# A change to a kernel

A Trainium2 kernel in raw Bass. Each change is traced through the code before it is run; then its result is given, and at the end why.

## The inputs

From the reference program:

~~~python
kernel_name = 'mk_vit_tower_postln_d1_tok_img1024_r4_b4d672'
~~~

The reference program's inputs, by name, type and shape:

~~~text
x: float32 [128, 3, 84, 84]
L0_tok_pixel_masks: float32 [4, 1, 168, 168]
L0_tok_conv_w: float32 [256, 3, 14, 14]
L0_tok_class_emb: float32 [256]
L0_tok_la_ln_q_g: float32 [256]
L0_tok_la_ln_q_b: float32 [256]
L0_tok_la_wq: float32 [256, 256]
L0_tok_la_ln_kv_g: float32 [256]
L0_tok_la_ln_kv_b: float32 [256]
L0_tok_la_wkv: float32 [256, 512]
L0_tok_la_proj_w: float32 [256, 256]
L0_tok_la_proj_b: float32 [256]
L0_tok_ga_ln_q_g: float32 [256]
L0_tok_ga_ln_q_b: float32 [256]
L0_tok_ga_wq: float32 [256, 256]
L0_tok_ga_ln_kv_g: float32 [256]
L0_tok_ga_ln_kv_b: float32 [256]
L0_tok_ga_wkv: float32 [256, 512]
L0_tok_ga_proj_w: float32 [256, 256]
L0_tok_ga_proj_b: float32 [256]
L0_tok_mod_w: float32 [256, 256]
L0_tok_mod_b: float32 [256]
L0_attn_Wq: float32 [256, 256]
L0_attn_bq: float32 [256]
L0_attn_Wk: float32 [256, 256]
L0_attn_bk: float32 [256]
L0_attn_Wv: float32 [256, 256]
L0_attn_bv: float32 [256]
L0_attn_rel_emb: float32 [16, 1023]
L0_ffn_W1: float32 [8, 256, 1024]
L0_ffn_b1: float32 [8, 1024]
L0_ffn_W2: float32 [8, 1024, 256]
L0_ffn_b2: float32 [8, 256]
L0_ffn_Wg: float32 [256, 8]
L0_ffn_bg: float32 [8]
~~~

## The kernel

This version passes the check below. Parts that the changes do not touch are left out, as marked.

~~~python
from contextlib import ExitStack
import concourse.bass as bass
from concourse import mybir
ALU = mybir.AluOpType
ACT = mybir.ActivationFunctionType
F32 = mybir.dt.float32
F32R = mybir.dt.float32r
U32 = mybir.dt.uint32
AX_X = mybir.AxisListType.X
EPS = 1e-5
def build(nc, x, conv_w, class_emb, q_g, q_b, wq, kv_g, kv_b, wkv, proj_w, proj_b, gq_g, gq_b, gwq,
          gkv_g, gkv_b, gwkv, gproj_w, gproj_b, mod_w, mod_b, aWq, abq, aWk, abk, aWv, abv, rel,
          W1, b1, W2, b2, Wg, bg, out):
    B, CIN, IMG, _ = x.shape
    C = conv_w.shape[0]
    PS = conv_w.shape[2]
    P = 128
    KC = C // P
    GRID = IMG // PS
    CS = 3
    NW = (GRID // CS) ** 2
    NP = CS * CS
# ... lines 23 to 25 left out
    T = NW + 1
    H16 = rel.shape[0]
    DK = C // H16
    E, _, HID = W1.shape
    J = HID // P
# ... lines 31 to 33 left out
    K = CL * PS
# ... lines 35 to 37 left out
    CW = C + 2
    GROUPS = [(0, 3), (3, NK)]
    TOK = T * P
    HALF = TOK // 2
    KV_LAG = 2
    CEN_RING = KV_LAG + 1
# ... lines 44 to 49 stand in the diff
        def sb(name, shape, dt=F32):
            return ctx.enter_context(nc.sbuf_tensor(name, shape, dt))
        def sem(name):
            return ctx.enter_context(nc.semaphore(name))
        psum = ctx.enter_context(nc.psum_tensor("psum", [P, 8, 512], F32))
        PATCH_BANK = (0, 1, 2)
        CONV_BANK = (3, 4)
        TURN_BANK = 5
        RESULT_BANK = (6, 7)
        WARM_BANK = 2
        LOW_BANK = (3, 4)
        SUM_BANK = (6, 7, 0, 1, 2)
        XT_BANK = (4, 5, 6)
# ... lines 63 to 80 stand in the diff
        rows_in = sb("rows_in", [E * J + 2 * KC, P])
        cols = sb("cols", [P, E * J + 2 * KC])
        b1_cols = cols[:, 0:E * J].rearrange("p (e j) -> p e j", e=E)
# ... lines 84 to 96 left out
        bn = sb("bn", [P, T, 6])
        mv = sb("mv", [P, T, 2])
        ve = sb("ve", [P, T])
        rs = sb("rs", [P, T])
# ... lines 101 to 108 left out
        def sbt(name, shape, dt=F32):
# ... lines 110 to 144 left out
        def sbs(name, shape, dt=F32):
# ... lines 146 to 160 left out
        w1_hi, w1_lo, w2_hi, w2_lo = [], [], [], []
        for u in range(2):
            for parts, name, shape in ((w1_hi, "w1_hi", [P, KC, HID]), (w1_lo, "w1_lo", [P, KC, HID]),
                                       (w2_hi, "w2_hi", [P, J, C]), (w2_lo, "w2_lo", [P, J, C])):
                parts.append(sb(f"{name}{u}", shape, F32R))
# ... lines 166 to 172 stand in the diff
        g8 = sb("g8", [P, 6, T, E])
        gt = sb("gt", [P, 10, T])
        top_at = sb("top_at", [P, T, E], U32)
        gates = sb("gates", [P, T, E])
        gates_t = sb("gates_t", [T * E, P])
        b2_wide = sb("b2_wide", [T * E, T, C])
        choice = sb("choice", [P, 2, T, E])
        chosen = sb("chosen", [P, T + 1, E])
        later = sb("later", [P, E, E])
        need = sb("need", [P, 6, E])
# ... lines 183 to 194 stand in the diff
        acc = sb("acc", [P, T, C])
        h_f = sb("h_f", [P, 2, TOK])
        h_hi = sb("h_hi", [P, 2, TOK], F32R)
        h_lo = sb("h_lo", [P, 2, TOK], F32R)
        fin = h1
# ... lines 200 to 214 left out
        stored = sem("stored")
# ... lines 216 to 239 left out
        var_done = sem("var_done")
        rstd_done = sem("rstd_done")
# ... lines 242 to 271 left out
        rows_found = sem("rows_found")
# ... lines 273 to 278 left out
        bank_free = sem("bank_free")
        y_stored = sem("y_stored")
        rows_fetched = [sem(f"rows_fetched_{i}") for i in range(T)]
        pool_lo_done = sem("pool_lo_done")
        minus_ident_made = sem("minus_ident_made")
        low_made = sem("low_made")
# ... lines 285 to 294 stand in the diff
        relu_done = sem("relu_done")
        h_hi_done = sem("h_hi_done")
        h_split = sem("h_split")
# ... lines 298 to 303 stand in the diff
        PROJ_STEP = (21, 30, 39, 47)
        RED_STEP = (10, 19, 28, 36)
# ... lines 306 to 321 left out
        STEPS = CLASSO + 6
        def extras(s):
            found = [("query", w) for w in range(NW) if s == NP * w + QUERY]
# ... lines 325 to 349 left out
        def copied(kind, w, part=0):
# ... lines 351 to 353 left out
            return n // CS, ((w % 2) * CS + n % CS) * PS
        VAR_ORDER = [found for s in range(STEPS) for found in
# ... lines 356 to 368 stand in the diff
            if own:
                return eng.tensor_tensor(prod[:, 0:w + 1, :], akv[:, T - 1 - w:T, 0:C],
                                         aq[:, w, :].unsqueeze(1).broadcast_to([P, w + 1, C]), ALU.mult)
            return eng.tensor_tensor(prod[:, w + 1 + a:w + 1 + b, :], aq[:, a:b, :],
                                     akv[:, T - 1 - w, 0:C].unsqueeze(1).broadcast_to([P, b - a, C]), ALU.mult)
        def chunk(h, j):
            return h[:, j % 4 // 2, j % 2 * HALF:j % 2 * HALF + BLOCK]
        def weigh_tokens(eng, i):
            return eng.tensor_tensor(att_prod[:, i].rearrange("p j (h d) -> p j h d", h=H16),
# ... lines 378 to 383 stand in the diff
            rows_of = x.rearrange("b c (r k) x -> r b c (k x)", k=PS)
            def load_lines(hy, r):
                sp.dma_start(lines[:, r].rearrange("p (c k) x -> p c (k x)", c=CIN),
                             rows_of[hy * CS + r]).then_inc(lines_loaded[r], 16)
            def load(dst, src, which):
                sp.dma_start(dst, src).then_inc(which, 16)
# ... lines 390 to 411 left out
            for r in range(CS):
                sp.wait_ge(patches_gathered, NP + CS * r + CS)
# ... lines 414 to 424 left out
            load_row("bg", bg, gate_loaded)
            load_weight(wg_sb[:], Wg, gate_loaded)
# ... lines 427 to 434 stand in the diff
            sp.dma_start(w2_raw[:], W2[DENSE].rearrange("(j p) c -> p j c", p=P)).then_inc(w2_loaded, 16)
            w1_rows = W1.rearrange("e (k p) h -> e p k h", p=P)
            w2_rows = W2.rearrange("e (j p) c -> e p j c", p=P)
            def load_weights(k, e, first=False):
                for n, (raw, rows, loaded) in enumerate(((w1_raw, w1_rows, w1_loaded), (w2_raw, w2_rows, w2_loaded))):
                    if first:
                        sp.wait_ge(low_made, J // 2 * (n + 1))
                    else:
                        sp.wait_ge(w_lo_done, J // 2 * (k - 2) + J // 4 * (n + 1))
                    sp.dma_start(raw[:], rows[bass.ds(e, 1)].rearrange("e p k h -> (e p) k h")).then_inc(loaded, 16)
            load_weights(1, E - 1, first=True)
            sp.wait_ge(b2_cleared, 1)
            for i in range(T):
                sp.dma_start(b2_wide[i * E:(i + 1) * E, i, :], b2).then_inc(b2_loaded, 16)
# ... lines 449 to 453 left out
            def store_outputs(b, u):
                sp.wait_ge(bank_free, b + 3)
                sp.dma_start(y_of_block[bass.ds(b, 1)].rearrange("b p a c -> (b p) a c"), y_block[:, u]
                             ).then_inc(y_stored, 16)
            sp.wait_ge(rows_sent, 16 * 2 * T)
            load_tokens(0, 0)
            sp.wait_ge(table_made, 1)
# ... lines 461 to 464 left out
            loops = sp.value_load(table[0:1, COUNT:COUNT + 1], min_val=1, max_val=PAIRS - 1)
            with sp.Fori(0, loops) as i:
                for u in range(2):
                    e = expert_at(2 * i + 2 + u)
                    sp.wait_ge(x_turned, 2 * i + 1 + u)
# ... lines 470 to 480 stand in the diff
                k, h = divmod(j, J // 2 // KC)
                wide = HID * KC // (J // 2)
                cut = slice(h * wide, (h + 1) * wide)
# ... lines 484 to 487 left out
        def _(act):
            act.wait_ge(conv_mean_made, 1)
            for k in range(NK):
                nc.scalar.activation(conv_hi[0:K, k, 0:C], psum[0:K, k, 0:C], ACT.Identity,
                                     bias=conv_mean[0:K, 1, k:k + 1]).then_inc(conv_hi_done, 1)
            act.wait_ge(cols_turned, 1)
            nc.scalar.activation(cols[:], psum[:, RESULT_BANK[0], 0:E * J + 2 * KC], ACT.Copy).then_inc(cols_copied, 1)
# ... lines 495 to 608 left out
            def block_relu(k, e, j):
                act.wait_ge(hidden_done, J * k + j + 1)
                act.wait_ge(h_split, J * k + j - 3)
                nc.scalar.activation(chunk(h_f, j), psum[:, j % 4, 0:BLOCK], ACT.Relu,
                                     bias=b1_cols[:, bass.ds(e, 1), j]).then_inc(relu_done, 1)
            def split_high(k, u, j):
                raw, hi, _ = piece(j)
# ... lines 616 to 619 left out
                nc.scalar.activation(hi(u), raw, ACT.Copy).then_inc(w_hi_done, 1)
            def pair_exp():
                act.wait_ge(shifted, NW + 4)
                nc.scalar.activation(gt[:, 6], gt[:, 5], ACT.Exp).then_inc(exp_done, 1)
# ... lines 624 to 627 left out
            def copy_outputs(b, u):
                act.wait_ge(hidden_used, J * (b + 2))
# ... lines 630 to 641 stand in the diff
                            tokens_high(b + 1, 1 - u)
                if more:
                    next_e = expert_at(b + 1)
# ... lines 645 to 651 stand in the diff
                split_high(1, 1, j)
            tokens_high(0, 0)
            for j in range(2):
                block_relu(1, E - 1, j)
            act.wait_ge(table_made, 1)
            loops = act.value_load(table[0:1, COUNT:COUNT + 1], min_val=1, max_val=PAIRS - 1)
# ... lines 658 to 665 stand in the diff
                for _ in range(n):
                    nc.tensor.matmul(psum[:, bank, 0:P], ident[:], ident[:], start=True, stop=True)
# ... lines 668 to 670 left out
            for k in range(NK):
                for h in range(KC):
                    last = nc.tensor.transpose(psum[0:K, k, h * P:(h + 1) * P],
                                               conv_raw[:, h, START[k] * PS:START[k] * PS + K], ident[:])
            last.then_inc(conv_w_turned, 1)
# ... lines 676 to 678 left out
            nc.tensor.transpose(psum[:, RESULT_BANK[0], 0:n], rows_in[:], ident[0:n, 0:n]).then_inc(cols_turned, 1)
            def kv_bias_product():
# ... lines 681 to 684 left out
                for k in range(KC):
                    last = nc.tensor.matmul(psum[:, RESULT_BANK[i % 2], :], kvb_wide[:, k, :], wkv_raw[:, k, :],
# ... lines 687 to 894 left out
            def outer(j):
                pe.wait_ge(h_split, j + 1)
                for i in range(T):
# ... lines 898 to 901 left out
                    for m, (h, w) in enumerate(passes):
                        last = nc.tensor.matmul(dst, h, w, start=(j == 0 and m == 0 and i % 2 == 0),
                                                stop=(j == J - 1 and m == 2), skip_group_check=True)
                last.then_inc(hidden_used, 1)
            def turn_tokens(b, u):
                pe.wait_ge(x_loaded[u], 8 * b + 16 - 8 * u)
                for k in range(KC):
                    for a in range(2):
                        last = nc.tensor.transpose(psum[:, GATE_BANK, k * BLOCK + a * P:k * BLOCK + (a + 1) * P],
                                                   x_block[:, u, a, k * P:(k + 1) * P], ident[:])
                last.then_inc(x_turned, 1)
            def block_hidden(b, u, j):
                if j == 0:
                    pe.wait_ge(xb_split, b + 1)
                    pe.wait_ge(w_lo_done, J // 2 * b + J // 4)
                pe.wait_ge(relu_done, J * b + J + j - 3)
                w_u = 1 - u
                cut = slice(j * P, (j + 1) * P)
                passes = [(w, xt) for k in range(KC) for w, xt in
                          ((w1_hi[w_u][:, k, cut], xb_hi[:, u, k, :]), (w1_hi[w_u][:, k, cut], xb_lo[:, u, k, :]),
                           (w1_lo[w_u][:, k, cut], xb_hi[:, u, k, :]))]
                for m, (w, xt) in enumerate(passes):
                    last = nc.tensor.matmul(psum[:, j % 4, 0:BLOCK], w, xt, start=(m == 0), stop=(m == len(passes) - 1))
                last.then_inc(hidden_done, 1)
            def block_outer(b, u, j):
                pe.wait_ge(h_split, J * b + J + j + 1)
                if j == 0:
                    pe.wait_ge(bank_free, b + 1)
                if j in (0, J // 2):
                    pe.wait_ge(w_lo_done, J // 2 * b + (3 if j == 0 else 4))
                w_u = 1 - u
                for a in range(2):
                    cut = slice(a * P, (a + 1) * P)
                    for m, (h, w) in enumerate(((h_hi, w2_hi), (h_hi, w2_lo), (h_lo, w2_hi))):
                        last = nc.tensor.matmul(psum[:, EXPERT_BANK + u, a * C:(a + 1) * C], chunk(h, j)[:, cut],
# ... lines 937 to 947 stand in the diff
                    last = nc.tensor.matmul(psum[:, GATE_BANK, n * E:(T + 1) * E], before[:] if n == 0 else all_ones[:],
                                            chosen[:, 0:T + 1 - n, :].rearrange("p t e -> p (t e)"),
                                            start=(n == 0), stop=(n == T), skip_group_check=True)
                last.then_inc(ranked, 1)
            hidden(0)
            for j in range(1, J):
# ... lines 954 to 957 left out
                if j == 3:
                    pe.wait_ge(gates_done, 1)
                    pe.wait_ge(rows_found, 1)
# ... lines 961 to 963 left out
            turn_tokens(0, 0)
# ... lines 965 to 970 stand in the diff
                    block_outer(b, u, j - 2)
                    if more and j == 5:
# ... lines 973 to 993 stand in the diff
                block(2 * i, 0)
# ... lines 995 to 1000 stand in the diff
            def link(ins):
                chain[0] += 1
                ins.then_inc(pool_chain, 1)
                pool.wait_ge(pool_chain, chain[0])
            link(nc.gpsimd.memset(ident[:], 0.0))
            nc.gpsimd.affine_select(out=ident[:], in_=ident[:], compare_op=ALU.not_equal, fill=1.0, base=0,
                                    pattern=[[-1, P]], channel_multiplier=1).then_inc(ident_made, 1)
            nc.gpsimd.memset(minus_half[:], -0.5)
            pool.wait_ge(ident_made, 1)
            nc.gpsimd.tensor_scalar(minus_ident[:], ident[:], -1.0, None, ALU.mult).then_inc(minus_ident_made, 1)
            link(nc.gpsimd.memset(before[:], 1.0))
            link(nc.gpsimd.affine_select(out=before[:], in_=before[:], compare_op=ALU.is_gt, fill=0.0, base=0,
                                         pattern=[[1, P]], channel_multiplier=-1))
            nc.gpsimd.memset(all_ones[:], 1.0)
            nc.gpsimd.memset(zeros[:], 0.0).then_inc(zeros_made, 1)
            link(nc.gpsimd.iota(spare_i[:], pattern=[[P, T]], base=SPARE, channel_multiplier=1))
# ... lines 1017 to 1022 stand in the diff
            def power(dst, src, done):
                nc.gpsimd.tensor_tensor(dst, src, minus_half[:, 0:src.shape[1]], ALU.pow).then_inc(done, 1)
# ... lines 1025 to 1048 left out
            for s in range(STEPS):
# ... lines 1050 to 1103 left out
                if s == CLASSQ - 1:
                    pool.wait_ge(var_done, VAR_ORDER.index(("class", 0)) + 1)
                    power(rs[:, NW:T], ve[:, NW:T], rstd_done)
            for i in ATT_ORDER:
# ... lines 1108 to 1118 stand in the diff
                nc.gpsimd.tensor_tensor(lo(u), raw, hi(u).bitcast(F32), ALU.subtract).then_inc(pool_lo_done, 1)
            split_low(1, 1, 0)
            pool.wait_ge(rows_found, 1)
            pool.wait_ge(x_cleared, 16)
            for k in range(2):
                for i in range(T):
                    nc.gpsimd.indirect_dma_start(x_rows, bass.IndirectOffsetOnAxis(ap=row_to[:, k, i:i + 1], axis=0),
                                                 h1[:, i, :], None).then_inc(rows_sent, 16)
# ... lines 1127 to 1129 left out
            loops = pool.value_load(table[0:1, COUNT:COUNT + 1], min_val=1, max_val=PAIRS - 1)
            with pool.Fori(0, loops) as i:
# ... lines 1132 to 1151 stand in the diff
            def link(ins):
                chain[0] += 1
                return ins.then_inc(dve_chain, 1)
            def settle():
                dve.wait_ge(dve_chain, chain[0])
# ... lines 1157 to 1199 left out
            def layer_norm_stats(src, i):
                link(V.bn_stats(bn[:, i, :], src))
                settle()
                link(V.bn_aggr(mv[:, i, :], bn[:, i, :]))
                settle()
                V.tensor_scalar(ve[:, i:i + 1], mv[:, i, 1:2], EPS, None, ALU.add).then_inc(var_done, 1)
# ... lines 1206 to 1439 left out
            def weigh(n):
                weigh_tokens(V, ATT_ORDER[n]).then_inc(dve_valued, 1)
            def stats(n):
                i = ATT_ORDER[n]
                dve.wait_ge(values_summed, n + 1)
                layer_norm_stats(psum[:, SUM_BANK[n], 0:C], i)
# ... lines 1446 to 1452 stand in the diff
                dve.wait_ge(xt_copied, n + 1)
                V.tensor_tensor(xt_lo[:, :, i * P:(i + 1) * P],
                                psum[:, XT_BANK[n % 3], 0:C].rearrange("p (k t) -> p k t", k=KC),
                                xt_hi[:, :, i * P:(i + 1) * P].bitcast(F32), ALU.subtract).then_inc(xt_split, 1)
# ... lines 1457 to 1512 left out
            def mark_choices():
                for k in range(2):
                    link(V.tensor_tensor(choice[:, k], iota8[:].unsqueeze(1).broadcast_to(per_token),
                                         gt[:, 3 + k].unsqueeze(2).broadcast_to(per_token), ALU.is_equal))
# ... lines 1517 to 1522 stand in the diff
                                         ALU.mult))
                settle()
                V.tensor_tensor(gates[:], g8[:, 0], g8[:, 5], ALU.add).then_inc(gates_done, 1)
            def find_rows():
# ... lines 1527 to 1551 left out
                link(V.tensor_tensor(placed[:], choice[:], place[:].unsqueeze(1).broadcast_to([P, 2, T, E]), ALU.mult))
# ... lines 1553 to 1558 stand in the diff
                settle()
                link(V.tensor_tensor(found[:, 2], found[:, 0], found[:, 1], ALU.mult))
                link(V.tensor_tensor(found[:, 3], gt[:, 8:10, :], found[:, 1], ALU.mult))
                settle()
                V.tensor_copy(row_from[:], found[:, 2]).then_inc(rows_found, 1)
# ... lines 1564 to 1589 left out
            def split_low(k, u, j):
                if j % 2 == 0:
                    return
                raw, hi, lo = piece(j)
                dve.wait_ge(w_hi_done, J * k + j + 1)
                dve.wait_ge(pool_lo_done, J // 2 * (k - 1) - 1 + (j + 1) // 2)
                V.tensor_tensor(lo(u), raw, hi(u).bitcast(F32), ALU.subtract).then_inc(w_lo_done, 1)
            def first_low(j, after, signal=True):
                raw, hi, lo = piece(j)
# ... lines 1599 to 1603 left out
            def block_split(k, j):
                dve.wait_ge(relu_done, J * k + j + 1)
                dve.wait_ge(hidden_used, J * k + j - 3)
                V.tensor_copy(chunk(h_hi, j), chunk(h_f, j)).then_inc(h_hi_done, 1)
                dve.wait_ge(h_hi_done, J * k + j + 1)
                V.tensor_tensor(chunk(h_lo, j), chunk(h_f, j), chunk(h_hi, j).bitcast(F32), ALU.subtract
                                ).then_inc(h_split, 1)
            def tokens_low(b, u):
                dve.wait_ge(xb_hi_done, b + 1)
                V.tensor_tensor(xb_lo[:, u], psum[:, GATE_BANK, :].rearrange("p (k t) -> p k t", k=KC),
                                xb_hi[:, u].bitcast(F32), ALU.subtract).then_inc(xb_split, 1)
            def add_dense(tiles):
                for i in tiles:
                    V.scalar_tensor_tensor(out=acc[:, i, :],
                                           in0=psum[:, EXPERT_BANK + i // 2, (i % 2) * C:(i % 2 + 1) * C],
# ... lines 1619 to 1627 stand in the diff
                            tokens_low(b + 1, 1 - u)
                    beside(j)
                if more:
# ... lines 1631 to 1646 stand in the diff
            gate_logits()
            gate_probs()
# ... lines 1649 to 1654 stand in the diff
            make_gates()
            split_hidden(2)
            find_sources()
# ... lines 1658 to 1663 stand in the diff
            split_hidden(5)
            first_low(2, 1)
# ... lines 1666 to 1671 left out
            dve.wait_ge(hidden_used, J)
            dve.wait_ge(acc_ready, BANKS)
# ... lines 1674 to 1680 left out
            loops = dve.value_load(table[0:1, COUNT:COUNT + 1], min_val=1, max_val=PAIRS - 1)
            with dve.Fori(0, loops) as i:
                block(2 * i, 0)
# ... lines 1684 to 1711 stand in the diff
    "L0_tok_ga_ln_q_g", "L0_tok_ga_ln_q_b", "L0_tok_ga_wq", "L0_tok_ga_ln_kv_g", "L0_tok_ga_ln_kv_b",
# ... lines 1713 to 1733 left out
~~~

## The check

Each version is built for the chip and then run in the instruction-level simulator with its race detector on. The run must end, and the outputs must be finite and agree with the reference within bounds. A version can fail by a data race, a semaphore race, a deadlock, NaN or inf, wrong values, a read of memory that it has not written, or a refusal by the build. The simulator fills memory that was never written with NaN and refuses most reads of bytes that still belong to an earlier tile. The race detector takes semaphore waits and drains, with what follows from them, as order. Queue order serves between TensorE's matmuls and transposes, except in the row-tile case below; on another engine it does not order a compute instruction's write after an earlier compute instruction's read, whatever the distance. It also counts as data races, when nothing orders them, two engines on one PSUM bank and 32-partition quadrant, reads included; two matmuls from different row tiles of one tiling mode into one bank and quadrant; and two Pool instructions in which different Q7 cores both read or both write the same 16 partitions, the cores being counted from each operand's start partition. A wait on an engine's compute instruction covers its earlier compute instructions. Most reads of SBUF or PSUM bytes last written under another tensor's name are refused, padding included.

## Change 1, to the kernel above

~~~diff
--- before.py
+++ after.py
@@ -44,6 +44,9 @@
     ATT_ORDER = tuple(range(T))
     BLOCK = 2 * P
     MAX_BLOCKS = 2 * T * P // BLOCK + E - 1
+    PAIRS = (MAX_BLOCKS + 1) // 2
+    TAGS = 4
+    ID, GATE, FIRST = C, C + 1, C + 3
     SPARE = MAX_BLOCKS * BLOCK
     BANKS = -(-T // 2)
     with ExitStack() as ctx:
@@ -63,18 +66,22 @@
         HIDDEN_BANK = (0, 2)
         EXPERT_BANK = 4
         GATE_BANK = 7
-        BIAS_BANK = 6
+        TILE_BANK = (6, 7, 4, 0, 1)
         ident = sb("ident", [P, P])
         minus_half = sb("minus_half", [P, 16])
         minus_ident = sb("minus_ident", [P, P], F32R)
         iota8i = sb("iota8i", [P, E], mybir.dt.int32)
         iota8 = sb("iota8", [P, E])
         wg_sb = sb("wg_sb", [P, KC, E])
-        zeros = sb("zeros", [P, C])
+        zeros = sb("zeros", [P, C + TAGS])
         all_ones = sb("all_ones", [P, P])
         before = sb("before", [P, P])
         spare_i = sb("spare_i", [P, T], mybir.dt.int32)
         spare = sb("spare", [P, T])
+        late_i = sb("late_i", [P, PAIRS - 2], mybir.dt.int32)
+        late_no = sb("late_no", [P, 2, PAIRS - 2])
+        slot_i = sb("slot_i", [P, 4], mybir.dt.int32)
+        slot_no = sb("slot_no", [P, 4])
         blocks_i = sb("blocks_i", [1, MAX_BLOCKS], mybir.dt.int32)
         block_no = sb("block_no", [1, MAX_BLOCKS])
         qkv_w = sb("qkv_w", [P, KC, 3 * C])
@@ -166,7 +173,7 @@
         att_prod = sb("att_prod", [P, T, T, C])
         att_s = sb("att_s", [P, 3, T, H16, T])
         att_m = sb("att_m", [P, 3, T, H16])
-        h1 = sb("h1", [P, T, C])
+        h1 = sb("h1", [P, T, C + TAGS])
         xt_f = sb("xt_f", [P, KC, TOK])
         xt_hi = sb("xt_hi", [P, KC, TOK], F32R)
         xt_lo = sb("xt_lo", [P, KC, TOK], F32R)
@@ -183,12 +190,16 @@
         place = sb("place", [P, T, E])
         placed = sb("placed", [P, 2, T, E])
         found = sb("found", [P, 4, 2, T])
+        last_base = sb("last_base", [P, 2])
+        last_row = sb("last_row", [P, 2, 2])
+        row_gate = sb("row_gate", [P, 3, 2, 2])
+        minus_mean = sb("minus_mean", [P, T])
         row_to = sb("row_to", [P, 2, T], U32)
         row_from = sb("row_from", [P, 2, T], U32)
         passed = sb("passed", [1, MAX_BLOCKS, E])
         order = sb("order", [1, 2, MAX_BLOCKS + 1])
         table = sb("table", [1, MAX_BLOCKS + 1], mybir.dt.int32)
-        x_block = sb("x_block", [P, 2, 2, C])
+        x_block = sb("x_block", [P, 2, 2, C + TAGS])
         xb_hi = sb("xb_hi", [P, 2, KC, BLOCK], F32R)
         xb_lo = sb("xb_lo", [P, 2, KC, BLOCK], F32R)
         y_block = sb("y_block", [P, 2, 2, C])
@@ -285,10 +296,19 @@
         low_copied = sem("low_copied")
         dense_added = sem("dense_added")
         table_made = sem("table_made")
+        late_made = sem("late_made")
+        ids_made = sem("ids_made")
+        tagged = sem("tagged")
+        row_gates_made = sem("row_gates_made")
+        one_hot_made = sem("one_hot_made")
+        last_half_done = sem("last_half_done")
+        y_hi_done = sem("y_hi_done")
+        y_split = sem("y_split")
+        acc_done = sem("acc_done")
+        combined = sem("combined")
+        minus_mean_made = sem("minus_mean_made")
         b2_cleared = sem("b2_cleared")
         b2_loaded = sem("b2_loaded")
-        gate_bias_done = sem("gate_bias_done")
-        gate_bias_used = sem("gate_bias_used")
         w_hi_done = sem("w_hi_done")
         w_lo_done = sem("w_lo_done")
         hidden_done = sem("hidden_done")
@@ -298,6 +318,7 @@
         hidden_used = sem("hidden_used")
         acc_ready = sem("acc_ready")
         fin_done = sem("fin_done")
+        fin_done_dve = sem("fin_done_dve")
         dve_chain = sem("dve_chain")
         pool_chain = sem("pool_chain")
         QUERY, SCORE, WEIGH, SUM = 11, 13, 16, 18
@@ -356,13 +377,15 @@
                      [("class", 0)] * (s == CLASSQ - 1)
                      + [("red", w) for w in range(NW) if s == RED_STEP[w]]
                      + [("local", w) for w in range(NW) if s == LOCAL_STEP[w]]]
-        VAR_ORDER += [("attention", i) for i in ATT_ORDER] + ["output", "output_last"]
+        VAR_ORDER += [("attention", i) for i in ATT_ORDER]
+        TAIL_ROOTS = [(0, 1), (1, 2), (2, 3), (3, 4), (4, 5)]
         DENSE = E - 2
         COUNT = MAX_BLOCKS
-        PAIRS = (MAX_BLOCKS + 1) // 2
-        x_rows = nc.dram_tensor("x_rows", [SPARE + TOK, C], F32, kind="Internal").ap()
+        x_rows = nc.dram_tensor("x_rows", [SPARE + TOK, C + TAGS], F32, kind="Internal").ap()
         y_rows = nc.dram_tensor("y_rows", [SPARE, C], F32, kind="Internal").ap()
         POOL_PAIRS = 3
+        DVE_TILES = 2
+        ACT_TILES = 3
         def pairs_step(w):
             return PAIR_STEP[w] if w < NW else CLASSO + 5
         def pair_products(eng, w, own, a, b):
@@ -378,6 +401,14 @@
                                      akv[:, :, C:2 * C].rearrange("p j (h d) -> p j h d", h=H16),
                                      att_s[:, 1, i].rearrange("p h j -> p j h").unsqueeze(3).broadcast_to(
                                          [P, T, H16, DK]), ALU.mult)
+        token_i = att_prod[:, 0, 2:T, :].rearrange("p k c -> p (k c)")[:, 0:TOK].bitcast(mybir.dt.int32)
+        token_no = xt_f.rearrange("p k t -> p (k t)")[:, 0:TOK]
+        def one_hot(u, a):
+            return (xt_hi, xt_lo)[u][:, a, :]
+        def last_y(u, a):
+            return xb_hi[:, u, a, :], xb_lo[:, u, a, :]
+        def tile_sum(i):
+            return psum[:, TILE_BANK[i], 0:C]
         block = ctx.enter_context(nc.Block())
         @block.sync
         def _(sp):
@@ -427,8 +458,8 @@
             load(rel_rows[:], rel[:, 0:2 * T - 1].partition_broadcast(P), rel_loaded)
             sp.wait_ge(zeros_made, 1)
             for scratch, cleared in ((x_rows, x_cleared), (y_rows, y_stored)):
-                n = scratch.shape[0] // P
-                sp.dma_start(scratch.rearrange("(n p) c -> p n c", p=P), zeros[:].unsqueeze(1).broadcast_to([P, n, C])
+                n, width = scratch.shape[0] // P, scratch.shape[1]
+                sp.dma_start(scratch.rearrange("(n p) c -> p n c", p=P), zeros[:, 0:width].unsqueeze(1).broadcast_to([P, n, width])
                              ).then_inc(cleared, 16)
             sp.wait_ge(patches_gathered, NT)
             sp.dma_start(w1_raw[:], W1[DENSE].rearrange("(k p) h -> p k h", p=P)).then_inc(w1_loaded, 16)
@@ -470,11 +501,12 @@
                     load_tokens(2 * i + 2 + u, u)
                     load_weights(2 * i + 3 + u, e)
                     store_outputs(2 * i + u, u)
-            store_outputs(2 * loops, 0)
-            store_outputs(2 * loops + 1, 1)
             for i in range(T):
-                sp.wait_ge(fin_done, i + 1)
-                sp.dma_start(out[:, i, :], fin[:, i, :]).then_inc(stored, 16)
+                if i < ACT_TILES:
+                    sp.wait_ge(fin_done, i + 1)
+                else:
+                    sp.wait_ge(fin_done_dve, i - ACT_TILES + 1)
+                sp.dma_start(out[:, i, :], fin[:, i, 0:C]).then_inc(stored, 16)
             sp.wait_ge(stored, 16 * T)
         def piece(j):
             if j < J // 2:
@@ -630,12 +662,36 @@
                 act.wait_ge(y_stored, 16 * b + 16)
                 nc.scalar.activation(y_block[:, u], psum[:, EXPERT_BANK + u, :].rearrange("p (a c) -> p a c", a=2),
                                      ACT.Copy).then_inc(bank_free, 1)
+            def last_high(b, u):
+                act.wait_ge(row_gates_made, 1)
+                for a in range(2):
+                    if u == 0:
+                        act.wait_ge(hidden_used, J * (b + 2))
+                    else:
+                        act.wait_ge(last_half_done, a + 1)
+                    nc.scalar.activation(last_y(u, a)[0], psum[:, EXPERT_BANK + u, a * C:(a + 1) * C], ACT.Copy,
+                                         scale=row_gate[:, 2, u, a:a + 1]).then_inc(y_hi_done, 1)
+            def last_relu(k, e, j):
+                act.wait_ge(hidden_done, J * k + j + 1)
+                act.wait_ge(hidden_used, J * k + j - 3)
+                act.wait_ge(h_split, J * k + j - 3)
+                for dst, done in ((h_hi, h_hi_done), (h_f, relu_done)):
+                    nc.scalar.activation(chunk(dst, j), psum[:, j % 4, 0:BLOCK], ACT.Relu,
+                                         bias=b1_cols[:, bass.ds(e, 1), j]).then_inc(done, 1)
+            def finish_tile(i):
+                act.wait_ge(minus_mean_made, i + 1)
+                src = acc[:, i, :] if i < DVE_TILES else tile_sum(i)
+                nc.scalar.activation(fin[:, i, 0:C], src, ACT.Identity, bias=minus_mean[:, i:i + 1],
+                                     scale=rs[:, i:i + 1]).then_inc(fin_done, 1)
             def expert_at(b):
                 return act.value_load(table[0:1, bass.ds(b, 1)], min_val=0, max_val=E - 1)
-            def block(b, u, more=True):
+            def block(b, u, more=True, last=False):
                 e = expert_at(b)
                 for j in range(2, J):
-                    block_relu(b + 1, e, j)
+                    if more:
+                        block_relu(b + 1, e, j)
+                    else:
+                        last_relu(b + 1, e, j)
                     if more:
                         split_high(b + 2, u, j - 2)
                         if j == 5:
@@ -645,7 +701,10 @@
                     for j in range(2):
                         block_relu(b + 2, next_e, j)
                         split_high(b + 2, u, J - 2 + j)
-                copy_outputs(b, u)
+                if last:
+                    last_high(b, u)
+                else:
+                    copy_outputs(b, u)
             pair_exp()
             for j in range(J):
                 relu(j)
@@ -658,8 +717,10 @@
             with act.Fori(0, loops) as i:
                 block(2 * i, 0)
                 block(2 * i + 1, 1)
-            block(2 * loops, 0)
-            block(2 * loops + 1, 1, more=False)
+            block(2 * loops, 0, last=True)
+            block(2 * loops + 1, 1, more=False, last=True)
+            for i in range(ACT_TILES):
+                finish_tile(i)
         @block.tensor
         def _(pe):
             def keep_warm(n, bank=WARM_BANK):
@@ -937,11 +998,22 @@
                                                 w[w_u][:, j, :], start=(j == 0 and m == 0 and a == 0),
                                                 stop=(j == J - 1 and m == 2), skip_group_check=True)
                 last.then_inc(hidden_used, 1)
-            def second_bias(tiles):
-                cut = slice(tiles[0], tiles[-1] + 1)
-                nc.tensor.matmul(psum[:, BIAS_BANK, 0:len(tiles) * C], gates_t[:],
-                                 b2_wide[:, cut, :].rearrange("r t c -> r (t c)"),
-                                 start=True, stop=True).then_inc(gate_bias_done, 1)
+            def second_bias(i):
+                nc.tensor.matmul(tile_sum(i), gates_t[:], b2_wide[:, i, :], start=True, stop=False)
+            def add_last(u, a, i, done=False):
+                if i == 0 or u == 0:
+                    pe.wait_ge(one_hot_made, 2 * u + a + 1)
+                hi, lo = last_y(u, a)
+                cut = slice(i * P, (i + 1) * P)
+                pe.wait_ge(y_hi_done, 2 * u + a + 1)
+                nc.tensor.matmul(tile_sum(i), one_hot(u, a)[:, cut], hi, start=False, stop=False)
+                pe.wait_ge(y_split, 2 * u + a + 1)
+                last = nc.tensor.matmul(tile_sum(i), one_hot(u, a)[:, cut], lo, start=False, stop=done)
+                if done:
+                    last.then_inc(combined, 1)
+            def add_acc(i):
+                pe.wait_ge(acc_done, i + 1)
+                nc.tensor.matmul(tile_sum(i), ident[:], acc[:, i, :], start=False, stop=False)
             def rank_tokens():
                 pe.wait_ge(chosen_made, 1)
                 for n in range(T + 1):
@@ -965,6 +1037,19 @@
             outer(J - 1)
             block_hidden(0, 0, 0)
             block_hidden(0, 0, 1)
+            def last_outers(b, u):
+                pe.wait_ge(h_split, J * b + J + J - 1)
+                w_u = 1 - u
+                for a in range(2):
+                    cut = slice(a * P, (a + 1) * P)
+                    for j in range(J - 2, J):
+                        if j == J - 1:
+                            pe.wait_ge(h_split, J * b + J + J)
+                        for m, (h, w) in enumerate(((h_hi, w2_hi), (h_hi, w2_lo), (h_lo, w2_hi))):
+                            last = nc.tensor.matmul(psum[:, EXPERT_BANK + u, a * C:(a + 1) * C], chunk(h, j)[:, cut],
+                                                    w[w_u][:, j, :], start=False, stop=(j == J - 1 and m == 2),
+                                                    skip_group_check=True)
+                    last.then_inc(last_half_done, 1)
             def block(b, u, more=True, beside=lambda j: None):
                 for j in range(2, J):
                     block_hidden(b, u, j)
@@ -973,21 +1058,25 @@
                         pe.wait_ge(xb_split, b + 1)
                         turn_tokens(b + 1, 1 - u)
                     beside(j)
-                for j in range(2):
-                    if more:
-                        block_hidden(b + 1, 1 - u, j)
+                if not more:
+                    last_outers(b, u)
+                for j in range(2 if more else 0):
+                    block_hidden(b + 1, 1 - u, j)
                     block_outer(b, u, J - 2 + j)
             def beside(n):
                 if n == 2:
                     pe.wait_ge(b2_loaded, 16 * T)
                     pe.wait_ge(dense_added, T - 2)
-                    second_bias(range(0, 2))
-                if n == 7:
-                    pe.wait_ge(gate_bias_used, 1)
-                    second_bias(range(2, 4))
+                    second_bias(0)
+                if n == J + 2:
+                    second_bias(1)
                 if n == J + 4:
-                    pe.wait_ge(gate_bias_used, 2)
-                    second_bias(range(4, T))
+                    pe.wait_ge(y_split, 2)
+                    second_bias(2)
+                if n == J + 7:
+                    for i in range(3):
+                        for a in range(2):
+                            add_last(0, a, i)
             pe.wait_ge(table_made, 1)
             loops = pe.value_load(table[0:1, COUNT:COUNT + 1], min_val=1, max_val=PAIRS - 1)
             with pe.Fori(0, loops) as i:
@@ -995,6 +1084,26 @@
                 block(2 * i + 1, 1)
             block(2 * loops, 0, beside=beside)
             block(2 * loops + 1, 1, more=False, beside=lambda j: beside(J + j))
+            pe.wait_ge(relu_done, 16 * loops + 3 * J)
+            second_bias(3)
+            add_last(1, 0, 0)
+            add_last(1, 0, 1)
+            add_last(1, 1, 0, done=True)
+            add_last(1, 1, 1, done=True)
+            add_acc(2)
+            add_last(1, 0, 2)
+            add_last(1, 1, 2, done=True)
+            add_last(0, 0, 3)
+            add_last(0, 1, 3)
+            add_acc(3)
+            add_last(1, 0, 3)
+            add_last(1, 1, 3, done=True)
+            second_bias(4)
+            add_last(0, 0, 4)
+            add_last(0, 1, 4)
+            add_acc(4)
+            add_last(1, 0, 4)
+            add_last(1, 1, 4, done=True)
         @block.gpsimd
         def _(pool):
             chain = [0]
@@ -1017,6 +1126,10 @@
             link(nc.gpsimd.tensor_copy(spare[:], spare_i[:]))
             link(nc.gpsimd.iota(blocks_i[:], pattern=[[1, MAX_BLOCKS]], base=0, channel_multiplier=0))
             link(nc.gpsimd.tensor_copy(block_no[:], blocks_i[:]))
+            link(nc.gpsimd.iota(late_i[:], pattern=[[2, PAIRS - 2]], base=4, channel_multiplier=0))
+            link(nc.gpsimd.tensor_copy(late_no[:, 0], late_i[:]))
+            link(nc.gpsimd.iota(slot_i[:], pattern=[[P, 4]], base=0, channel_multiplier=1))
+            nc.gpsimd.tensor_copy(slot_no[:], slot_i[:]).then_inc(late_made, 1)
             nc.gpsimd.iota(iota8i[:], pattern=[[1, E]], base=0, channel_multiplier=0).then_inc(consts_made, 1)
             pool.wait_ge(consts_made, 1)
             nc.gpsimd.tensor_copy(iota8[:], iota8i[:]).then_inc(consts_made, 1)
@@ -1108,11 +1221,12 @@
                 pool.wait_ge(var_done, VAR_ORDER.index(("attention", i)) + 1)
                 power(rs[:, i:i + 1], ve[:, i:i + 1], rstd_done)
             pool.wait_ge(h1_done, T)
+            link(nc.gpsimd.tensor_copy(h1[:, :, ID], spare[:]))
             nc.gpsimd.memset(chosen[:, T, :], 0.0)
             nc.gpsimd.memset(b2_wide[:], 0.0).then_inc(b2_cleared, 1)
             for b in range(BANKS):
                 cut = slice(2 * b, min(2 * b + 2, T))
-                nc.gpsimd.tensor_copy(acc[:, cut, :], h1[:, cut, :]).then_inc(acc_ready, 1)
+                nc.gpsimd.tensor_copy(acc[:, cut, :], h1[:, cut, 0:C]).then_inc(acc_ready, 1)
             def split_low(k, u, j):
                 raw, hi, lo = piece(j)
                 pool.wait_ge(w_hi_done, J * k + j + 1)
@@ -1132,20 +1246,30 @@
                 for u in range(2):
                     for j in range(0, J, 2):
                         split_low(2 * i + 2 + u, u, j)
-            for j in range(0, J, 2):
-                split_low(2 * loops + 2, 0, j)
-            pool.wait_ge(y_stored, 32 * loops + 48)
-            link(nc.gpsimd.tensor_tensor(ve[:, 0:1], all_ones[:, 0:1], all_ones[:, 0:1], ALU.mult))
-            pool.wait_ge(rows_found, 2)
-            for i in range(T):
+            def fetch_rows(i):
                 for k in range(2):
                     nc.gpsimd.indirect_dma_start(att_prod[:, i, k, :], None, y_rows,
                                                  bass.IndirectOffsetOnAxis(ap=row_from[:, k, i:i + 1], axis=0)
                                                  ).then_inc(rows_fetched[i], 16)
-            pool.wait_ge(var_done, VAR_ORDER.index("output") + 1)
-            power(rs[:, 0:T - 1], ve[:, 0:T - 1], rstd_done)
-            pool.wait_ge(var_done, VAR_ORDER.index("output_last") + 1)
-            power(rs[:, T - 1:T], ve[:, T - 1:T], rstd_done)
+            split_low(2 * loops + 2, 0, 0)
+            split_low(2 * loops + 2, 0, 2)
+            link(nc.gpsimd.iota(token_i, pattern=[[1, TOK]], base=SPARE, channel_multiplier=0))
+            nc.gpsimd.tensor_copy(token_no, token_i).then_inc(ids_made, 1)
+            split_low(2 * loops + 2, 0, 4)
+            pool.wait_ge(rows_found, 2)
+            pool.wait_ge(y_stored, 32 * loops + 16)
+            link(nc.gpsimd.tensor_tensor(ve[:, 0:1], all_ones[:, 0:1], all_ones[:, 0:1], ALU.mult))
+            fetch_rows(0)
+            split_low(2 * loops + 2, 0, J - 2)
+            for i in range(1, T):
+                fetch_rows(i)
+            for n, (a, b) in enumerate(TAIL_ROOTS):
+                pool.wait_ge(var_done, len(VAR_ORDER) + n + 1)
+                power(rs[:, a:b], ve[:, a:b], rstd_done)
+                pool.wait_ge(rstd_done, len(VAR_ORDER) + n + 1)
+                for i in range(a, min(b, ACT_TILES)):
+                    nc.gpsimd.tensor_scalar(minus_mean[:, i:i + 1], mv[:, i, 0:1], -1.0, rs[:, i:i + 1], ALU.mult,
+                                            ALU.mult).then_inc(minus_mean_made, 1)
         @block.vector
         def _(dve):
             chain = [0]
@@ -1446,7 +1570,7 @@
             def normalise(n):
                 i = ATT_ORDER[n]
                 dve.wait_ge(rstd_done, VAR_ORDER.index(("attention", i)) + 1)
-                V.tensor_scalar(h1[:, i, :], psum[:, SUM_BANK[n], 0:C], mv[:, i, 0:1], rs[:, i:i + 1],
+                V.tensor_scalar(h1[:, i, 0:C], psum[:, SUM_BANK[n], 0:C], mv[:, i, 0:1], rs[:, i:i + 1],
                                 ALU.subtract, ALU.mult).then_inc(h1_done, 1)
             def split_tokens(n):
                 i = ATT_ORDER[n]
@@ -1517,6 +1641,17 @@
                 settle()
                 dve.wait_ge(b2_cleared, 1)
                 V.tensor_tensor(chosen[:, 0:T, :], choice[:, 0], choice[:, 1], ALU.add).then_inc(chosen_made, 1)
+            def tag_tokens():
+                V.tensor_copy(h1[:, :, GATE:GATE + 2], gt[:, 8:10, :].rearrange("p k t -> p t k")).then_inc(tagged, 1)
+            def find_last():
+                dve.wait_ge(late_made, 1)
+                link(V.tensor_scalar(late_no[:, 1], late_no[:, 0], need[:, 4, 0:1], None, ALU.is_lt))
+                settle()
+                link(V.tensor_reduce(last_base[:, 0:1], late_no[:, 1], AX_X, ALU.add))
+                settle()
+                link(V.tensor_scalar(last_base[:, 1:2], last_base[:, 0:1], 2.0 * BLOCK, 2.0 * BLOCK, ALU.mult, ALU.add))
+                settle()
+                link(V.tensor_scalar(last_row.rearrange("p u a -> p (u a)"), slot_no[:], last_base[:, 1:2], None, ALU.add))
             def make_gates():
                 for k in range(2):
                     link(V.tensor_tensor(g8[:, 5 * (1 - k)], choice[:, k], gt[:, 8 + k].unsqueeze(2).broadcast_to(per_token),
@@ -1553,6 +1688,8 @@
                 settle()
                 link(V.tensor_reduce(found[:, 0], placed[:], AX_X, ALU.add))
                 settle()
+                V.tensor_copy(h1[:, :, FIRST], found[:, 0, 0]).then_inc(tagged, 1)
+                dve.wait_ge(tagged, 2)
                 V.tensor_copy(row_to[:], found[:, 0]).then_inc(rows_found, 1)
             def find_sources():
                 link(V.tensor_scalar(found[:, 1], found[:, 0], float(SPARE), None, ALU.is_lt))
@@ -1619,9 +1756,17 @@
                                            scalar=gates[:, i, DENSE:DENSE + 1], in1=acc[:, i, :],
                                            op0=ALU.mult, op1=ALU.add
                                            ).then_inc(bank_free if i in (1, 3) else dense_added, 1)
+            def last_split(k, j):
+                dve.wait_ge(relu_done, J * k + j + 1)
+                dve.wait_ge(h_hi_done, J * k + j + 1)
+                V.tensor_tensor(chunk(h_lo, j), chunk(h_f, j), chunk(h_hi, j).bitcast(F32), ALU.subtract
+                                ).then_inc(h_split, 1)
             def block(b, u, more=True, beside=lambda j: None):
                 for j in range(2, J):
-                    block_split(b + 1, j)
+                    if more:
+                        block_split(b + 1, j)
+                    else:
+                        last_split(b + 1, j)
                     if more:
                         split_low(b + 2, u, j - 2)
                         if j == 5:
@@ -1631,16 +1776,53 @@
                     for j in range(2):
                         block_split(b + 2, j)
                         split_low(b + 2, u, J - 2 + j)
+            def gate_rows():
+                settle()
+                first, both = x_block[:, :, :, FIRST], x_block[:, :, :, GATE:GATE + 2]
+                link(V.tensor_tensor(row_gate[:, 0], first, last_row[:], ALU.is_equal))
+                link(V.tensor_tensor(row_gate[:, 1], first, last_row[:], ALU.not_equal))
+                settle()
+                for n in range(2):
+                    link(V.tensor_tensor(row_gate[:, n], row_gate[:, n], both[:, :, :, n], ALU.mult))
+                settle()
+                V.tensor_tensor(row_gate[:, 2], row_gate[:, 0], row_gate[:, 1], ALU.add).then_inc(row_gates_made, 1)
+            def last_low(u):
+                dve.wait_ge(row_gates_made, 1)
+                for a in range(2):
+                    dve.wait_ge(y_hi_done, 2 * u + a + 1)
+                    hi, lo = last_y(u, a)
+                    V.scalar_tensor_tensor(out=lo, in0=psum[:, EXPERT_BANK + u, a * C:(a + 1) * C],
+                                           scalar=row_gate[:, 2, u, a:a + 1], in1=hi.bitcast(F32),
+                                           op0=ALU.mult, op1=ALU.subtract).then_inc(y_split, 1)
+            def mark_tokens(u):
+                dve.wait_ge(ids_made, 1)
+                for a in range(2):
+                    V.tensor_scalar(one_hot(u, a), token_no, x_block[:, u, a, ID:ID + 1], None, ALU.is_equal
+                                    ).then_inc(one_hot_made, 1)
+            def add_fetched(i):
+                dve.wait_ge(rows_fetched[i], 2 * 16)
+                if i == 0:
+                    dve.wait_ge(dense_added, T - 2)
+                    dve.wait_ge(bank_free, 2)
+                link(V.scalar_tensor_tensor(out=acc[:, i, :], in0=att_prod[:, i, 0, :], scalar=found[:, 3, 0, i:i + 1],
+                                            in1=acc[:, i, :], op0=ALU.mult, op1=ALU.add))
+                settle()
+                V.scalar_tensor_tensor(out=acc[:, i, :], in0=att_prod[:, i, 1, :], scalar=found[:, 3, 1, i:i + 1],
+                                       in1=acc[:, i, :], op0=ALU.mult, op1=ALU.add).then_inc(acc_done, 1)
             def beside(n):
-                if n in (5, J + 2, J + 6):
-                    r = (5, J + 2, J + 6).index(n)
-                    a, b = 2 * r, min(2 * r + 2, T)
-                    dve.wait_ge(gate_bias_done, r + 1)
-                    if r == 0:
-                        dve.wait_ge(dense_added, T - 2)
-                        dve.wait_ge(bank_free, 2)
-                    V.tensor_tensor(acc[:, a:b, :], psum[:, BIAS_BANK, 0:(b - a) * C].rearrange("p (i c) -> p i c", c=C),
-                                    acc[:, a:b, :], ALU.add).then_inc(gate_bias_used, 1)
+                if n == 6:
+                    gate_rows()
+                if n == J + 2:
+                    last_low(0)
+                if n == J + 3:
+                    mark_tokens(0)
+                if n == J + 4:
+                    mark_tokens(1)
+                if n == J + 5:
+                    add_fetched(0)
+                    add_fetched(1)
+                if n == J + 6:
+                    add_fetched(2)
             dve.wait_ge(consts_made, 2)
             link(V.tensor_tensor(later[:], iota8[:].unsqueeze(1).broadcast_to([P, E, E]),
                                  iota8[:].unsqueeze(2).broadcast_to([P, E, E]), ALU.is_gt))
@@ -1649,6 +1831,7 @@
             gate_choice()
             pair_softmax()
             mark_choices()
+            tag_tokens()
             split_hidden(0)
             find_rows()
             split_hidden(1)
@@ -1658,6 +1841,7 @@
             split_hidden(3)
             make_table()
             split_hidden(4)
+            find_last()
             dve.wait_ge(gates_turned, 1)
             V.tensor_copy(gates_t[:], psum[0:T * E, GATE_BANK, 0:P]).then_inc(gates_t_copied, 1)
             first_low(1, 1, signal=False)
@@ -1684,28 +1868,22 @@
                 block(2 * i + 1, 1)
             block(2 * loops, 0, beside=beside)
             block(2 * loops + 1, 1, more=False, beside=lambda j: beside(J + j))
-            dve.wait_ge(gate_bias_used, BANKS)
-            dve.wait_ge(rows_found, 2)
+            add_fetched(3)
+            add_fetched(4)
+            last_low(1)
             for i in range(T):
-                dve.wait_ge(rows_fetched[i], 2 * 16)
-                for k in range(2):
-                    link(V.scalar_tensor_tensor(out=acc[:, i, :], in0=att_prod[:, i, k, :], scalar=found[:, 3, k, i:i + 1],
-                                                in1=acc[:, i, :], op0=ALU.mult, op1=ALU.add))
+                dve.wait_ge(combined, i + 1)
+                src = tile_sum(i)
+                if i < DVE_TILES:
+                    dve.wait_ge(acc_done, i + 1)
+                    link(V.tensor_tensor(acc[:, i, :], src, acc[:, i, :], ALU.add))
                     settle()
-                link(V.bn_stats(bn[:, i, :], acc[:, i, :]))
-                settle()
-                link(V.bn_aggr(mv[:, i, :], bn[:, i, :]))
-                if i == T - 2:
-                    settle()
-                    V.tensor_scalar(ve[:, 0:T - 1], mv[:, 0:T - 1, 1], EPS, None, ALU.add).then_inc(var_done, 1)
-            settle()
-            V.tensor_scalar(ve[:, T - 1:T], mv[:, T - 1:T, 1], EPS, None, ALU.add).then_inc(var_done, 1)
-            dve.wait_ge(rstd_done, VAR_ORDER.index("output") + 1)
-            for i in range(T):
-                if i == T - 1:
-                    dve.wait_ge(rstd_done, VAR_ORDER.index("output_last") + 1)
-                V.tensor_scalar(fin[:, i, :], acc[:, i, :], mv[:, i, 0:1], rs[:, i:i + 1], ALU.subtract, ALU.mult
-                                ).then_inc(fin_done, 1)
+                    src = acc[:, i, :]
+                layer_norm_stats(src, i)
+            for i in range(ACT_TILES, T):
+                dve.wait_ge(rstd_done, len(VAR_ORDER) + i + 1)
+                V.tensor_scalar(fin[:, i, 0:C], tile_sum(i), mv[:, i, 0:1], rs[:, i:i + 1], ALU.subtract, ALU.mult
+                                ).then_inc(fin_done_dve, 1)
 _INS = [
     "x", "L0_tok_conv_w", "L0_tok_class_emb", "L0_tok_la_ln_q_g", "L0_tok_la_ln_q_b", "L0_tok_la_wq",
     "L0_tok_la_ln_kv_g", "L0_tok_la_ln_kv_b", "L0_tok_la_wkv", "L0_tok_la_proj_w", "L0_tok_la_proj_b",
~~~

### Trace

1. Hunks in order.
   - Constants PAIRS, TAGS=4, ID, GATE, FIRST. BIAS_BANK goes and TILE_BANK = (6, 7, 4, 0, 1) comes. zeros, h1 and x_block widen by 4 columns.
   - New small tiles: late, slot, last_base, last_row, row_gate, minus_mean. New semaphores replace the gate_bias pair.
   - VAR_ORDER loses its output entries, TAIL_ROOTS comes, and x_rows widens. token_i and token_no lie over att_prod and xt_f. one_hot lies over xt_hi/xt_lo, last_y over xb_hi/xb_lo.
   - SP: clears with two widths, drops the last two store_outputs, and waits on two fin semaphores.
   - ACT: last_high, last_relu, finish_tile.
   - PE: second_bias per tile, add_last, add_acc, last_outers, new tail.
   - Pool: iotas, the ID tag, token numbers, earlier gathers, tail roots.
   - DVE: tags, find_last, last_split, gate_rows, last_low, mark_tokens, add_fetched, new tail.

2. Sizes. GATE_BANK is read whole as "p (k t)" with BLOCK=256, so KC=2 and C=256. TILE_BANK and PROJ_STEP give T=5. `J // 2 * b + (3 if j == 0 else 4)` fits J=8. With E=8, MAX_BLOCKS=12, PAIRS=6, SPARE=3072, TOK=640. Tag columns are 256 (ID), 257-258 (GATE) and 259 (FIRST), inside 260.

3. Do the tags reach DRAM in time? DVE writes GATE and then FIRST, each raising `tagged`, and runs `dve.wait_ge(tagged, 2)` before the copy that raises rows_found. Pool links its ID copy and waits `rows_found, 1` before the scatter. All four columns are ordered. Padding rows hold zero from the wider `zeros`, so their ID 0 matches no token number (3072 and up) and their gates are 0.

4. Does last_base name the last pair? late_no holds 4, 6, 8, 10. If need[:,4,0] is the block total (its definition is left out), 5 blocks give count 1, base 512*1+512=1024=512*loops with loops=2. Twelve blocks give 4 and 2560, with loops=5. The arithmetic agrees.

5. Are unsaved rows gathered? The last two blocks are no longer stored, so their y_rows stay zero from the clear. `pool.wait_ge(y_stored, 32 * loops + 16)` is the clear (16) plus 2*loops stores. The gathers add zero for those rows, and PE adds the real ones through one_hot.

6. Overlays. token_i takes 640 of 768 words in att_prod slots 2..4, while gathers write slots 0 and 1. one_hot takes xt_hi/xt_lo, last used by the dense pass. last_high(·,0) writes xb_hi[:,0] after `hidden_used, J*(b+2)`, when block 2*loops has no hidden matmul left. Closed.

7. Reused banks. Bank 6 is freed by `dense_added, T - 2`. Bank 7's last token transpose has been read, since block_hidden(2*loops+1, ·, 0) waited xb_split. Bank 4 waits `y_split, 2`. Banks 0 and 1 wait `relu_done, 16*loops+3*J`, which is J*(2*loops+3), the last relu. All are ordered at their start.

8. h_hi_done now has two producers. With k=2*loops+2, DVE still runs block_split(k, 0) and (k, 1), each raising h_hi_done and then waiting for J*k+1 and J*k+2. ACT raises it for j=2 in last_relu, after hidden_done J*k+3, hidden_used J*k-1 and h_split J*k-1.
   - Can ACT's j=2 come before DVE's j=0? PE's hidden j=2 follows outer 7 of block 2*loops, which waits only h_split J*k. That is DVE's split of the previous block's j=7.
   - last_high(2*loops, 0) adds hidden_used J*k and row_gates_made, both met without block_split(k, 0).
   - So an ACT increment can meet DVE's wait for J*k+1. split_high's waits are partly left out, so this is a likely semaphore race; normally DVE would already be past it, because last_high takes time.

9. h_hi and h_lo data. ACT's `hidden_used, J*k+j-3` covers PE's reads of chunk j-4, and `h_split, J*k+j-3` covers DVE's reads. h_lo's rewrite follows relu_done from ACT. No separate data fault here.

10. last_high and last_low for u=0, bank 4. ACT reads columns 0:256, raises y_hi_done to 1, then reads 256:512 and raises 2. The second ACT read has no new wait on DVE. DVE's last_low(0) runs for a=0 after `y_hi_done, 1` and reads `psum[:, EXPERT_BANK + u, 0:C]`. Nothing orders that read with ACT's a=1 read of the same bank. PSUM is [P, 8, 512] fp32, so both halves are one 2 KiB bank across all four quadrants. The Trainium skill's PSUM page states that ScalarE-read with VectorE-read on one bank and quadrant collides, disjoint columns included.
   - Could another DVE wait cover it? last_low(0) comes after last_split(k, 2), which waits relu_done J*k+3. ACT issues last_relu(k, 2) after last_high(2*loops, 0), since `last_high` ends ACT's block 2*loops. A wait on an ACT instruction covers its earlier ones, so both bank 4 reads are finished. u=0 closes.

11. The same question for u=1, bank 5. PE runs last_outers(2*loops+1, 1): six matmuls for a=0 into columns 0:256, `last.then_inc(last_half_done, 1)`, then six for a=1 into columns 256:512 of the same bank.
   - ACT's `act.wait_ge(last_half_done, a + 1)` releases a=0 at the value 1, and ACT reads `psum[:, EXPERT_BANK + u, 0:C]`, bank 5.
   - Does PE wait for that read before its a=1 matmuls? Its waits there are h_split J*k+7 (stated before the loop) and J*k+8. Both were already met in a=0, and neither comes from last_high.
   - Does ACT wait for a=1? Its other wait is row_gates_made, and its earlier work is last_relu(·, 7), which precedes the a=0 j=7 matmuls.
   - So PE writes bank 5 and ACT reads bank 5 on the same quadrants with no order either way. The columns differ, but the PSUM page's rule is to guard by bank and quadrant, not by address.

12. The second half repeats it. DVE's last_low(1) is released for a=0 at y_hi_done 3, while ACT's a=1 read of bank 5 waits only last_half_done 2. No relu follows last_high(·,1), so step 10's cover is absent. `combined` and `y_split` come later and do not order it.

13. Remaining tail. PE add_last(1, 0, 0) waits y_hi_done 3 and y_split 3, on bank 6, apart from bank 5. TILE 0 and 1 are read by DVE after `combined`. finish_tile(2) reads bank 4 after minus_mean_made 3, which follows DVE's statistics. DVE's final reads of banks 0 and 1 are alone there. rstd_done len+i+1 matches TAIL_ROOTS. fin_done and fin_done_dve are separate, three and two counts. No cycle appears: Pool's gathers need only stores of blocks below 2*loops.

14. Ranking. The bank 5 conflict of step 11 is unordered on every schedule, and PE's a=1 matmuls follow the release directly, so real overlap is expected. Step 12 is the same kind. The shared h_hi_done of step 8 comes earlier in program order but depends on left-out waits and on DVE lagging. The forecast is a data race on PSUM, with a semaphore race as the alternative.

Verdict before the run: it fails with a data race (chance of passing: 9 in 100).

### Result

The version failed with a semaphore race.

~~~text
SemaphoreRace: Activation (I-1530) increments semaphore 212:h_hi_done from 50 to 51 and is not ordered after DVE (I-6128)'s wait for it >= 49, which can be met by DVE (I-6126) (incremented it to 49) and also by this update: on hardware the wait may pass after either.
~~~

## Trying a fix

Step 8 found this fault: DVE's I-6126 raises h_hi_done to 49, J*k+1 with J=8 and k=6; I-6128 waits for it, and last_relu's first increment, 50 to 51, is ACT's. A separate ACT count cures it. The PSUM conflicts of steps 11 and 12 are closed as well.

~~~diff
--- before.py
+++ after.py
@@ -303,4 +303,5 @@
         one_hot_made = sem("one_hot_made")
         last_half_done = sem("last_half_done")
+        last_hi_done = sem("last_hi_done")
         y_hi_done = sem("y_hi_done")
         y_split = sem("y_split")
@@ -669,5 +670,5 @@
                         act.wait_ge(hidden_used, J * (b + 2))
                     else:
-                        act.wait_ge(last_half_done, a + 1)
+                        act.wait_ge(last_half_done, 2)
                     nc.scalar.activation(last_y(u, a)[0], psum[:, EXPERT_BANK + u, a * C:(a + 1) * C], ACT.Copy,
                                          scale=row_gate[:, 2, u, a:a + 1]).then_inc(y_hi_done, 1)
@@ -676,5 +677,5 @@
                 act.wait_ge(hidden_used, J * k + j - 3)
                 act.wait_ge(h_split, J * k + j - 3)
-                for dst, done in ((h_hi, h_hi_done), (h_f, relu_done)):
+                for dst, done in ((h_hi, last_hi_done), (h_f, relu_done)):
                     nc.scalar.activation(chunk(dst, j), psum[:, j % 4, 0:BLOCK], ACT.Relu,
                                          bias=b1_cols[:, bass.ds(e, 1), j]).then_inc(done, 1)
@@ -1759,5 +1760,5 @@
             def last_split(k, j):
                 dve.wait_ge(relu_done, J * k + j + 1)
-                dve.wait_ge(h_hi_done, J * k + j + 1)
+                dve.wait_ge(last_hi_done, j - 1)
                 V.tensor_tensor(chunk(h_lo, j), chunk(h_f, j), chunk(h_hi, j).bitcast(F32), ALU.subtract
                                 ).then_inc(h_split, 1)
@@ -1790,5 +1791,5 @@
                 dve.wait_ge(row_gates_made, 1)
                 for a in range(2):
-                    dve.wait_ge(y_hi_done, 2 * u + a + 1)
+                    dve.wait_ge(y_hi_done, 2 * u + 2)
                     hi, lo = last_y(u, a)
                     V.scalar_tensor_tensor(out=lo, in0=psum[:, EXPERT_BANK + u, a * C:(a + 1) * C],
~~~

Only DVE now raises h_hi_done, and last_hi_done runs 1 to 6 on ACT, matching j - 1 for j from 2 to 7. ACT reads bank 5 after both PE halves, and DVE after both ACT reads. No new wait closes a cycle, since PE needs neither before last_outers ends. The risks are one more semaphore and some further fault in the long new tail or in its overlays on left-out code. Chance of passing: 72 in 100.

The patched version passed the check.

The run confirms that the patched version passes with the separate count and the bank 5 waits together; neither was tested alone, and no chip ran it. `last_hi_done` cures the fault. By the printed code, keeping the shared count and having ACT wait for `h_split` at J*k + 2 in `last_relu` would also cure it, since DVE raises that only after both of its own waits on `h_hi_done`; this was not run. The patch gives up ACT's half 0 read beside PE's half 1 and DVE's half 0 beside ACT's half 1. For u = 0, `2 * u + 2` repeats order that step 10 found.

## Why change 1 failed

For a wait for at least a count, where every increment is 1 as here, an uncounted increment is safe only if it is ordered after the wait or after the increments that the wait counted; ACT's was after neither. Before the change every printed `h_hi_done` increment of the expert blocks came from DVE's `block_split`, so one queue ordered them.

The second conflict, which no run reported, falls under the check's rule on two engines in one PSUM bank and quadrant. Before the change `copy_outputs` read the whole bank once, after `hidden_used` had counted both of PE's halves, and DVE did not read it there.

A chip could be harmed if DVE lagged: the wait could pass on ACT's increment, and the h_lo subtraction would read an unfinished copy. The Trainium skill's VectorE page says DRAIN does not make that same-engine read safe. Not run.

The trace in hindsight. Step 8 had the cause, with the right producers and waits, but left it "a likely semaphore race; normally DVE would already be past it". That weighed timing, where the check asks for order: no printed wait places ACT's j = 2 after DVE's wait, so it is as unordered as the bank conflict.

Step 14 then put bank 5 first, although it noted that the semaphore "comes earlier in program order". The shared count is met at j = 2 of the last block, while `last_outers` and `last_high` on bank 5 stand at its end.

Steps 11 and 12 hold by the printed code as a data race in the failing version, though no run reports it. The patched version does not have it: ACT waits for both of PE's halves, and DVE for both of ACT's reads.

To carry over. When a second engine begins to raise a counting semaphore another engine waits on, look for order that puts its increment after each earlier wait that it could meet, or after the increments which that wait counted; without either, rank it by where it stands in program order, not by how late the engine usually is.
